# A change to a kernel

A Trainium2 kernel in raw Bass. Each change is traced through the code before it is run; then its result is given, and at the end why.

## The inputs

From the reference program:

~~~python
kernel_name = 'mk_gnn_resnorm_d2_gnn_r64_06a3cc'
~~~

The reference program's inputs, by name, type and shape:

~~~text
x: float32 [100000, 128]
src: int32 [25000]
dst: int32 [25000]
L0_gnn_W_msg: float32 [256, 128]
L0_gnn_b_msg: float32 [128]
L0_gnn_W_upd: float32 [256, 128]
L0_gnn_b_upd: float32 [128]
L1_gnn_W: float32 [128, 128]
L1_gnn_att_src: float32 [1, 4, 32]
L1_gnn_att_dst: float32 [1, 4, 32]
~~~

## The kernel

This version passes the check below. Parts that the changes do not touch are left out, as marked.

~~~python
from contextlib import ExitStack
import numpy as np
import concourse.bass as bass
from concourse import mybir
F32, BF16, F16, I32 = mybir.dt.float32, mybir.dt.bfloat16, mybir.dt.float16, mybir.dt.int32
ALU = mybir.AluOpType
ACT = mybir.ActivationFunctionType
AX = mybir.AxisListType
P = 128
EPS = 1e-5
ROOT_EPS = EPS ** 0.5
SLOPE = 0.2
BIG = 1e30
TINY = 1e-30
ROUND = 1.5 * 2.0 ** 30
NO_ROW = 1e6
LATE, LATE_COLS = 18, 196
SOFT_BACK1 = 2
SOFT_MAX = 10
SOFT_BACK2 = 15
SOFT_EXP = 18
# ... lines 22 to 28 stand in the diff
    E = src.shape[0]
    H, HD = att_src.shape[1], att_src.shape[2]
    T = -(-E // P)
    ST = 4
    NV = T // ST
    J = 4
    GROUP = P * J
# ... lines 36 to 42 stand in the diff
    D0 = C0 + NV + len(C_MORE)
    D_DENSE = NG - D0
    assert D_DENSE < NV
    assert D == P and T == NV * ST and N == FULL * GROUP + TAIL * J and NG == 4 * NV
    assert T * P - E < T and NV % 4 == 1
    NU = T // 2
    A_LOOK, A_NU = 8, 40
    EARLY = P - LATE
    LP = 126
# ... lines 52 to 61 left out
    with ExitStack() as ctx:
        def sb(name, shape, dt=F32):
            return ctx.enter_context(nc.sbuf_tensor(name, shape, dt))
        def sem(name):
            return ctx.enter_context(nc.semaphore(name))
        def sems(name, n):
            return [sem(f"{name}{k}") for k in range(n)]
        bank = ctx.enter_context(nc.psum_tensor("bank", [P, 8, 512], F32))
        rows = sb("rows", [P, T, D])
# ... lines 71 to 83 left out
        first_end = sb("first_end", [P, T])
# ... lines 85 to 88 left out
        first_w = sb("first_w", [P, H])
        first_bn = sb("first_bn", [P, 6])
        first_mv = sb("first_mv", [P, 6])
        deg = sb("deg", [P, T])
        src_half = sb("src_half", [P, T])
        count_t = sb("count_t", [P, T])
        look = sb("look", [P, 2, T + 1], F16)
        first_half = sb("first_half", [P, 1])
        ends = sb("ends", [P, 2])
# ... lines 98 to 103 stand in the diff
        keys16 = hA.rearrange("p h t -> p (h t)")[:, 0:T].bitcast(F16)
        diff16 = hA.rearrange("p h t -> p (h t)")[:, T:T + P // 2].bitcast(F16)
        src_b2 = hB.rearrange("p h t -> p (h t)")[:, 0:4 * P].rearrange("p (k c) -> p k c", k=2)
        ge = hB.rearrange("p h t -> p (h t)")[:, 4 * P:6 * P].bitcast(F16).rearrange("p (k c) -> p k c", k=2)
        carry4 = sb("carry4", [P, H])
        carry_row = sb("carry_row", [P, D])
        carry_deg = sb("carry_deg", [P, 1])
        carry_from = sb("carry_from", [P, P])
# ... lines 112 to 149 left out
        first_x1, first_h, first_sum, first_out = [y_e[:, 1, k * D:(k + 1) * D] for k in range(4)]
        first_self = x1_t[:, 0:D]
# ... lines 152 to 164 left out
        src_loaded, dst_loaded, w_loaded = sem("src_loaded"), sem("dst_loaded"), sem("w_loaded")
        att_loaded = sem("att_loaded")
        pool_const = sem("pool_const")
        keys_made, look_pe, look_ready, src_cols_saved = sem("keys_made"), sem("look_pe"), sem("look_ready"), sem("src_cols_saved")
        src_b_landed, ge_made, look_made, found = sems("src_b_landed", 4), sem("ge_made"), sem("look_made"), sem("found")
        code_made, q_made_rows = sem("code_made"), sem("q_made_rows")
        masks_made, masks_chain = sem("masks_made"), sem("masks_chain")
        setup_dve, setup_pe, weights_ready = sem("setup_dve"), sem("setup_pe"), sem("weights_ready")
        x_loaded, out_stored = sems("x_loaded", 4), sems("out_stored", 4)
        xt_made, xt_ready, yz_made = sem("xt_made"), sem("xt_ready"), sem("yz_made")
        stats_done, q_made, s_made, out_ready = sem("stats_done"), sem("q_made"), sem("s_made"), sem("out_ready")
        root_done, ms_made, root_o_done = sem("root_done"), sem("ms_made"), sem("root_o_done")
        src_landed, src_saved, scanned = sems("src_landed", 4), sems("src_saved", 2), sem("scanned")
        a1_made, at_ready, a2_made, ysrc_made = sem("a1_made"), sem("at_ready"), sem("a2_made"), sem("ysrc_made")
        carry_made, carry_ready, carry_done = sem("carry_made"), sem("carry_ready"), sem("carry_done")
        dst_landed = sems("dst_landed", 4)
        sums_made, e1_made, et_ready, e2_made = sem("sums_made"), sem("e1_made"), sem("et_ready"), sem("e2_made")
        delta_made, y_made, sq_done, r_made = sem("delta_made"), sem("y_made"), sem("sq_done"), sem("r_made")
        x1_made, e3_made, x1t_ready, e4_made = sem("x1_made"), sem("e3_made"), sem("x1t_ready"), sem("e4_made")
        a_kept = sem("a_kept")
        y_stored, node_stored = sems("y_stored", 2), sems("node_stored", 2)
        h_kept, h_stored = sem("h_kept"), sem("h_stored")
        late_idx_saved, late_idx_loaded = sem("late_idx_saved"), sem("late_idx_loaded")
        late_saved, late_loaded, late_scattered = sem("late_saved"), sem("late_loaded"), sem("late_scattered")
        due_made, h_loaded, first_h_landed, tail_carried = (sem("due_made"), sems("h_loaded", 4), sem("first_h_landed"),
                                                            sem("tail_carried"))
        ys_loaded, ds_landed = sems("ys_loaded", 4), sems("ds_landed", 4)
        sq2_done, c3_made, yt_ready, c4_made = sem("sq2_done"), sem("c3_made"), sem("yt_ready"), sem("c4_made")
        r2_made, h2_made = sem("r2_made"), sem("h2_made")
        alpha_made, soft_dve, soft_pe, soft_act = sem("alpha_made"), sem("soft_dve"), sem("soft_pe"), sem("soft_act")
        weighted, summed = sem("weighted"), sem("summed")
        sums_stored = sems("sums_stored", 4)
        first_x1_landed, first_sum_landed = sem("first_x1_landed"), sem("first_sum_landed")
        first_self_made, first_total, first_chain = sem("first_self_made"), sem("first_total"), sem("first_chain")
        first_root_done, first_fin, first_scattered = sem("first_root_done"), sem("first_fin"), sem("first_scattered")
        node_loaded = sems("node_loaded", 4)
# ... lines 201 to 206 stand in the diff
        def atleast(eng, s, value):
            if not isinstance(value, int) or value > 0:
                eng.wait_ge(s, value)
        def group(g):
            return g, g // 4, g % 4
        def over_steps(g0, step):
            for v in range(NV):
                step(v, v // 4, v % 4, group(g0 + v), v == 0)
        def b_groups(v):
            return [] if v in B_LESS else [group(B0 + v - sum(w < v for w in B_LESS))]
        def over_b_steps(step):
            for v in range(NV):
                step(v, v // 4, v % 4, b_groups(v), v == 0)
        def c_groups(v):
            g = C0 + v + sum(w < v for w in C_MORE)
            return [group(g + k) for k in range(2 if v in C_MORE else 1)]
# ... lines 223 to 228 stand in the diff
            return group(D0 + v - 1) if 0 < v <= D_DENSE else None
        def over_d_steps(step):
            for v in range(NV):
                step(v, v // 4, v % 4, d_group(v), d_prior(v))
        def batch(v):
            return v if v < 2 else 1 + v // 2
        def steps_of(b):
# ... lines 236 to 241 stand in the diff
            n, u, k = g
            return (n - 1, u - 1, 3) if k == 0 else (n - 1, u, k - 1)
        def parts_of(g):
            return TAIL if isinstance(g[0], int) and g[0] == NG - 1 else P
        def prior(g):
            return None if g[0] == 0 else before(g)
        def fills(v):
            return v // 2 + 1
# ... lines 250 to 252 left out
        def h_buf(v):
            return (node if v % 4 < 2 else e_t)[:, v % 2, :]
        def late_buf(k):
            return x_in[:, k, :] if k < 4 else out_st[:, k - 4, :]
        def step_cols(table, v):
            return table[:, bass.ds(v * ST * D, ST * D)]
# ... lines 259 to 261 left out
        def _(sp):
# ... lines 263 to 267 left out
            sp.dma_start(b_rows, b_upd.rearrange("(a d) -> a d", a=1).to_broadcast([P, D])).then_inc(w_loaded, 16)
            sp.dma_start(bm_row, b_msg.rearrange("(a d) -> a d", a=1).to_broadcast([P, D])).then_inc(w_loaded, 16)
# ... lines 270 to 279 left out
            with nc.allow_non_contiguous_dma(reason="the first destination of each partition"):
                sp.dma_start(next_first[0:P - 1, :], dst[T:P * T - T + 1 + 0:T].rearrange("(p t) -> p t", t=1)
                             ).then_inc(dst_loaded, 16)
            def load_x(g):
# ... lines 284 to 290 left out
                else:
                    sp.dma_start(x_in[:, k, :], x_main[bass.ds(n, 1)].rearrange("a p f -> (a p) f")
                                 ).then_inc(x_loaded[k], 16)
            def store_out(g):
# ... lines 295 to 300 left out
                else:
                    sp.dma_start(out_main[bass.ds(n, 1)].rearrange("a p f -> (a p) f"), out_st[:, k, :]
# ... lines 303 to 313 left out
            def load_src(u):
                atleast(sp, ge_made, u - 3)
                if u == 0:
                    sp.wait_ge(src_cols_saved, 32)
                sp.dma_start(src_buf(u), src_cols[2 * u:2 * u + 2, :].rearrange("(a t) p -> a (t p)", a=1
                                                                                ).to_broadcast([P, 2 * P])
                             ).then_inc(src_b_landed[u % 4], 16)
            def step_a(v, i, s, g, first):
# ... lines 322 to 327 left out
                if 0 <= v - A_LOOK + 3 < A_NU:
                    load_src(v - A_LOOK + 3)
# ... lines 330 to 337 left out
            def store_node(v, i, s):
                sp.wait_ge(x1_made, v + 1)
                sp.dma_start(node_rows[:, bass.ds(v * ST * D, ST * D)], node[:, s % 2, :]).then_inc(node_stored[s % 2], 16)
            def store_y(v, s):
                sp.wait_ge(y_made, v + 1)
                sp.dma_start(y_rows[:, bass.ds(v * ST * D, ST * D)], y_e[:, s % 2, :]).then_inc(y_stored[s % 2], 16)
# ... lines 344 to 346 left out
            def step_b(v, i, s, gs, first):
                for g in gs:
# ... lines 349 to 351 left out
                if not first:
# ... lines 353 to 358 left out
            def load_ys(v):
                atleast(sp, c3_made, v - 3)
                atleast(sp, sq2_done, v - 3)
                sp.dma_start(ring[:, v % 4, :], src_rows[:, bass.ds(v * ST * D, ST * D)]).then_inc(ys_loaded[v % 4], 16)
            sp.wait_ge(src_saved[0], 16 * (NV // 2 + 1))
            sp.wait_ge(src_saved[1], 16 * (NV // 2))
            sp.wait_ge(e1_made, NV)
            for v in range(4):
                load_ys(v)
# ... lines 368 to 379 stand in the diff
                    dense(g)
            over_c_steps(step_c)
            sp.wait_ge(node_stored[0], 16 * (NV // 2 + 1))
            sp.wait_ge(node_stored[1], 16 * (NV // 2))
            sp.wait_ge(h_stored, 16 * NV)
            sp.wait_ge(c3_made, NV)
            sp.wait_ge(sq2_done, NV)
            sp.wait_ge(c4_made, NV)
            def load_d(v):
                atleast(sp, total_made, v - 3)
                sp.dma_start(ring[:, v % 4, :], step_cols(node_rows, v)).then_inc(node_loaded[v % 4], 16)
                atleast(sp, parts_made, v - 3)
                sp.dma_start(h_buf(v), step_cols(h_rows, v)).then_inc(h_loaded[v % 4], 16)
            def store_sums(v):
                sp.wait_ge(summed, v * ST + ST)
                sp.dma_start(step_cols(src_rows, v), rows[:, v * ST:(v + 1) * ST, :].rearrange("p a d -> p (a d)")
                             ).then_inc(sums_stored[v % 4], 16)
            def store_late(v):
                sp.wait_ge(fin_made, v + 1)
                sp.dma_start(step_cols(late_rows, v), rows[EARLY:P, v * ST:(v + 1) * ST, :].rearrange("p a d -> p (a d)")
# ... lines 400 to 428 left out
        def _(pool):
# ... lines 430 to 443 left out
            pool.affine_select(out=head_mask, in_=head_mask, compare_op=ALU.is_ge, fill=0.0, base=0,
                               pattern=[[-HD, H]], channel_multiplier=1).then_inc(pool_const, 1)
            pool.wait_ge(pool_const, 6)
            pool.affine_select(out=head_mask, in_=head_mask, compare_op=ALU.is_ge, fill=0.0, base=HD - 1,
                               pattern=[[HD, H]], channel_multiplier=-1).then_inc(pool_const, 1)
# ... lines 449 to 452 left out
            def gather(table, idx, t, dest, landed):
                pool.indirect_dma_start(dest, None, table, bass.IndirectOffsetOnAxis(ap=idx[:, t:t + 1], axis=0)
                                        ).then_inc(landed, 16)
            def tile_of(buf, k, j):
                return buf[:, k, j * D:(j + 1) * D]
# ... lines 458 to 478 left out
            for v in range(NV):
# ... lines 480 to 482 left out
                for j in range(ST):
                    t = v * ST + j
                    pool.indirect_dma_start(tile_of(ring, k, j), None, y_rows.rearrange("p (t d) -> (p t) d", d=D),
                                            bass.IndirectOffsetOnAxis(ap=q_i[:, t:t + 1], axis=0),
# ... lines 487 to 490 left out
            pool.wait_ge(ge_made, NU)
            for dest, table, landed in ((first_x1, node_rows, first_x1_landed), (first_h, h_rows, first_h_landed)):
                pool.indirect_dma_start(dest, None, table.rearrange("p (t d) -> (p t) d", d=D),
                                        bass.IndirectOffsetOnAxis(ap=first_at[:, :], axis=0)).then_inc(landed, 16)
# ... lines 495 to 499 left out
            for v in range(NV):
                if v == NV - 1:
                    for k in range(4):
                        pool.wait_ge(sums_stored[k], 16 * ((NV - 1 - k) // 4 + 1))
                    pool.indirect_dma_start(first_sum, None, src_rows.rearrange("p (t d) -> (p t) d", d=D),
                                            bass.IndirectOffsetOnAxis(ap=first_at[:, :], axis=0)
                                            ).then_inc(first_sum_landed, 16)
                pool.wait_ge(fin_made, v + 1)
                for j in range(ST):
                    t = v * ST + j
                    pool.indirect_dma_start(out[:, :], bass.IndirectOffsetOnAxis(ap=dst_inner[0:EARLY, t:t + 1], axis=0),
                                            rows[0:EARLY, t, :], None, bounds_check=last_node, oob_is_err=False
                                            ).then_inc(out_scattered, 16)
            pool.wait_ge(late_idx_loaded, 16)
            for k in range(LS):
                pool.wait_ge(late_loaded, 16 * LS)
                for i in range(4 * k, min(4 * k + 4, LT)):
                    pool.indirect_dma_start(out[:, :], bass.IndirectOffsetOnAxis(ap=late_i[0:LP, i:i + 1], axis=0),
# ... lines 518 to 520 left out
            pool.indirect_dma_start(out[:, :], bass.IndirectOffsetOnAxis(ap=first_write[:, :], axis=0), first_out, None,
# ... lines 522 to 526 left out
        def _(pe):
# ... lines 528 to 569 left out
            def transpose4(b, buf):
                for j in range(ST):
                    mm = pe.transpose(bank[:, b, j * P:(j + 1) * P], buf[:, j * D:(j + 1) * D], ident[:, :])
# ... lines 573 to 598 left out
            def look_bank(u):
                return (6 if u < A_NU else 4) + u % 2
            def look_up(u):
                pe.wait_ge(ge_made, u + 1)
                atleast(pe, found, u - 1)
                if u == 0:
                    pe.wait_ge(look_ready, 2)
                if u == A_NU:
                    pe.wait_ge(a_kept, NV)
                for a in range(2):
                    c = a * (T + 4)
                    pe.matmul(bank[:, look_bank(u), c:c + T + 1], ge[:, u % 2, a * P:(a + 1) * P], look[:, 0, :],
                              start=True, stop=False)
                    mm = pe.matmul(bank[:, look_bank(u), c:c + T + 1], ge[:, u % 2, a * P:(a + 1) * P], look[:, 1, :],
                                   start=False, stop=True)
                mm.then_inc(look_made, 1)
            def step_a(v, i, s, g, first):
# ... lines 616 to 620 left out
                if 0 <= v - A_LOOK < A_NU:
                    look_up(v - A_LOOK)
# ... lines 623 to 632 left out
            def e2(v, s):
                pe.wait_ge(et_ready, v + 1)
                atleast(pe, y_made, v)
                if v == 0:
                    pe.wait_ge(found, A_NU)
# ... lines 638 to 647 left out
                    pe.wait_ge(carry_done, 1)
                transpose4(4, node[:, k, :]).then_inc(e3_made, 1)
            def e4(v):
                pe.wait_ge(x1t_ready, v + 1)
                for j in range(ST):
                    mm = pe.matmul(bank[:, 4 + j // 2, (j % 2) * HB:(j % 2 + 1) * HB], x1_t[:, j * P:(j + 1) * P],
                                   w_ha[:, :], start=True, stop=True)
                mm.then_inc(e4_made, 1)
# ... lines 656 to 669 stand in the diff
            pe.wait_ge(carry_ready, 1)
# ... lines 671 to 676 stand in the diff
                pe.wait_ge(soft_dve, count)
                pe.matmul(region, lhsT, rhs, start=True, stop=True).then_inc(soft_pe, 1)
            def c3(v, k):
                pe.wait_ge(ds_landed[v % 4], 16 * ST * (v // 4 + 1))
                atleast(pe, yt_ready, v)
                transpose4(1, ring[:, v % 4, :]).then_inc(c3_made, 1)
            def c4(v, k):
                pe.wait_ge(yt_ready, v + 1)
                atleast(pe, h2_made, v)
                if v == 0:
                    pe.wait_ge(soft_dve, SOFT_BACK1 + 1)
                for j in range(ST):
                    mm = pe.matmul(bank[:, 6 + j // 2, (j % 2) * HA:(j % 2 + 1) * HA], e_t[:, k, j * P:(j + 1) * P],
                                   w_ha[:, 0:HA], start=True, stop=True)
                mm.then_inc(c4_made, 1)
            def step_c(v, i, s, gs, first):
                g = gs[0]
# ... lines 694 to 704 stand in the diff
                if first:
                    soft_matmul(SOFT_BACK1, back_from[:, :], hA[:, :, 0], bank[:, 6, 0:H])
                else:
                    c4(v - 1, (s + 1) % 2)
            over_c_steps(step_c)
            make_yz(LAST_C)
            c3(NV - 1, (NV - 1) % 2)
            c4(NV - 1, (NV - 1) % 2)
            pe.wait_ge(h2_made, NV)
            soft_matmul(SOFT_MAX, ones_f[:, :], rest, bank[:, 1, :])
            soft_matmul(SOFT_BACK2, back_from[:, :], hA[:, :, 0], bank[:, 4, 0:H])
            soft_matmul(SOFT_SUM, carry_from[:, :], hA[:, :, T - 1], bank[:, 5, 0:H])
            soft_matmul(SOFT_BACK3, back_from[:, :], hA[:, :, 0], bank[:, 6, 0:H])
# ... lines 718 to 721 left out
            def total_terms(v, s):
                pe.wait_ge(parts_made, v + 1)
                pe.matmul(bank[:, 4 + s, :], ident[:, :], self_term[:, v % 2, :], start=False, stop=False)
                pe.wait_ge(summed, v * ST + ST)
                pe.matmul(bank[:, 4 + s, :], ident[:, :], rows[:, v * ST:(v + 1) * ST, :].rearrange("p a d -> p (a d)"),
                          start=False, stop=True).then_inc(total_made, 1)
            def step_d(v, i, s, g, done):
# ... lines 729 to 732 left out
                if v == 0:
                    pe.wait_ge(soft_dve, SOFT_W)
# ... lines 735 to 737 left out
            pe.matmul(bank[:, 1, 0:D], carry_from[:, :], rows[:, T - 1, :], start=True, stop=False).then_inc(tail_carried, 1)
            pe.wait_ge(first_x1_landed, 16)
            pe.matmul(bank[:, 1, 0:D], ident[:, :], first_x1, start=False, stop=False)
            pe.wait_ge(first_self_made, 1)
            pe.matmul(bank[:, 1, 0:D], ident[:, :], first_self, start=False, stop=False)
# ... lines 743 to 745 left out
        def _(act):
            def mean_square(out1, in_, squares_to):
                return nc.scalar.activation(squares_to, in_, ACT.Square, scale=float(D) ** -0.5, accum_out=out1)
            def dense_stats(g):
                n, u, k = g
                parts = parts_of(g)
                for half in range(2):
                    act.wait_ge(yz_made, 2 * n + half + 1)
                    for j in range(2):
                        last = mean_square(q_z[0:parts, half, j:j + 1], bank[0:parts, YZ_BANK + half, j * 256:j * 256 + 256],
                                           squares[0:parts, half, j, :])
                    last.then_inc(stats_done, 1)
# ... lines 758 to 761 left out
            def keep_a1(v, k):
                act.wait_ge(a1_made, v + 1)
                atleast(act, a2_made, v - 1)
                nc.scalar.copy(e_t[:, k, :], bank[:, 1, :]).then_inc(at_ready, 1)
            def keep_ysrc(v, i, s):
                act.wait_ge(a2_made, v + 1)
                atleast(act, src_saved[s % 2], 16 * (fills(v) - 1))
                nc.scalar.copy(y_src[:, s % 2, :], bank[:, 4, :]).then_inc(ysrc_made, 1)
            def step_a(v, i, s, g, first):
# ... lines 771 to 777 left out
            def keep_e1(v, k):
# ... lines 779 to 782 left out
                nc.scalar.copy(e_t[:, k, :], bank[:, 1, :]).then_inc(et_ready, 1)
            def keep_e3(v):
                act.wait_ge(e3_made, v + 1)
                atleast(act, e4_made, v)
                nc.scalar.copy(x1_t[:, :], bank[:, 4, :]).then_inc(x1t_ready, 1)
            def edge_squares(v, rows_of, used, done):
                atleast(act, used, v)
                for j in range(ST):
                    last = mean_square(ms_e[:, j:j + 1], rows_of[:, j * D:(j + 1) * D], squares_e[:, j, :])
                last.then_inc(ms_made, 1)
                act.wait_ge(ms_made, v + 1 if done is sq_done else v + 1 + NV)
                nc.scalar.activation(root_e[:, :], ms_e[:, :], ACT.Sqrt, bias=eps_col[:, 1:2]).then_inc(done, 1)
            def keep_h(v):
# ... lines 796 to 799 left out
                nc.scalar.copy(h_st.rearrange("p (b j c) -> p b j c", b=2, j=2),
                               bank[:, 4:6, 0:2 * HB].rearrange("p b (j c) -> p b j c", c=HB)[:, :, :, 0:D]).then_inc(h_kept, 1)
            def step_b(v, i, s, gs, first):
                if v >= 2:
                    keep_h(v - 2)
                for g in gs:
                    dense_stats(prior(g))
                if not first:
# ... lines 808 to 817 left out
            def keep_c3(v, k):
                act.wait_ge(c3_made, v + 1)
                atleast(act, c4_made, v - 1)
                nc.scalar.copy(e_t[:, k, :], bank[:, 1, :]).then_inc(yt_ready, 1)
            def step_c(v, i, s, gs, first):
                if not first:
                    keep_c3(v - 1, (s + 1) % 2)
                for g in gs:
# ... lines 826 to 832 left out
            act.wait_ge(soft_dve, SOFT_EXP)
            nc.scalar.activation(hB[:, :, :], hB[:, :, :], ACT.Exp).then_inc(soft_act, 1)
            act.wait_ge(soft_dve, SOFT_EXP2)
            nc.scalar.activation(hC[:, :, :], hC[:, :, :], ACT.Exp).then_inc(soft_act, 1)
            nc.scalar.activation(eps_col[:, 3:4], eps_col[:, 0:1], ACT.Sqrt, bias=eps_col[:, 1:2])
            def keep_xt_d(g):
# ... lines 839 to 844 left out
                nc.scalar.copy(dst4, src4).then_inc(xt_ready, 1)
# ... lines 846 to 850 left out
            def finish(v):
                act.wait_ge(norm_ready, batch(v) + 1)
                act.wait_ge(sums_stored[v % 4], 16 * (v // 4 + 1))
                if v < NV - 1:
                    act.wait_ge(summed, v * ST + ST + 1)
                else:
                    act.wait_ge(tail_carried, 1)
                for j in range(ST):
# ... lines 859 to 867 stand in the diff
                    dense_stats(done)
                if v in (1, 2):
                    finish(v - 1)
                if v < 2:
                    root(v)
                elif v >= 4 and v % 2 == 0:
                    root(batch(v - 1))
            act.wait_ge(c4_made, NV)
# ... lines 876 to 886 left out
        def _(dve):
            v_ = nc.vector
            chain = {"setup": 0, "masks": 0, "soft": 0, "first": 0}
# ... lines 890 to 897 left out
            def make_masks():
# ... lines 899 to 922 left out
                mask_step(v_.tensor_tensor(first_end[:, :], in_first[:, :], is_last[:, :], ALU.mult))
                mask_step(v_.tensor_reduce(first_n[:, 1:2], first_end[:, :], AX.X, ALU.add))
# ... lines 925 to 931 left out
            def make_weights():
# ... lines 933 to 973 left out
                for bias, blocks in ((bias_yz, (0, 1)), (bias_y, (0, 0)), (bias_c, (2, 2))):
                    for c, m in enumerate(blocks):
                        last = v_.tensor_copy(bias[:, :].rearrange("p (a c) -> p a c", a=2)[:, :, c * D:(c + 1) * D],
                                              acc_b[:, m * D:(m + 1) * D].rearrange("p (u d) -> p u d", u=1
                                                                                    ).to_broadcast([P, 2, D]))
                last.then_inc(weights_ready, 1)
# ... lines 980 to 990 left out
            def finish_half(g, half):
# ... lines 992 to 1000 left out
                s2 = s_z[0:parts, half, :].rearrange("p (j u) -> p j u", u=1).to_broadcast([parts, 2, D])
                o2 = out_st[0:parts, k, half * 2 * D:(half + 1) * 2 * D].rearrange("p (j d) -> p j d", j=2)
                v_.tensor_tensor(o2, z2, s2, ALU.mult).then_inc(out_ready, 1)
            def scan_tile(v, s, j):
                t = v * ST + j
                got = bank[:, 5, j * D:(j + 1) * D]
                if isinstance(t, int) and t == 0:
                    v_.tensor_copy(rows[:, 0, :], got).then_inc(scanned, 1)
                    return
                dve.wait_ge(scanned, t)
                v_.scalar_tensor_tensor(rows[:, bass.ds(t, 1), :].rearrange("p a d -> p (a d)"),
                                        rows[:, bass.ds(t - 1, 1), :].rearrange("p a d -> p (a d)"),
                                        same[:, bass.ds(t, 1)], got, ALU.mult, ALU.add).then_inc(scanned, 1)
# ... lines 1014 to 1032 left out
            def reached(u):
                dve.wait_ge(src_b_landed[u % 4], 16 * (u // 4 + 1))
                atleast(dve, look_made, u - 1)
                v_.tensor_scalar(ge[:, u % 2, :], src_buf(u), first_half[:, :], None, ALU.is_gt).then_inc(ge_made, 1)
            def find(u):
                b = (6 if u < A_NU else 4) + u % 2
                dve.wait_ge(look_made, u + 1)
                both = bank[:, b, 0:2 * (T + 4)].rearrange("p (a t) -> p a t", a=2)
                c = 2 * u % 16
                v_.tensor_copy(counted[:, c:c + 2].rearrange("p (a t) -> p a t", t=1), both[:, :, T:T + 1])
                for a in range(2):
                    t = 2 * u + a
                    last = v_.scalar_tensor_tensor(both[:, a, 0:T], both[:, a, 0:T], src_half[:, t:t + 1], count_t[:, :],
                                                   ALU.is_equal, ALU.mult, accum_out=place[:, c + a:c + a + 1])
                last.then_inc(found, 1)
            def name_rows(m):
                t0, t1 = 8 * m, min(8 * m + 8, T)
                w = t1 - t0
                c = t0 % 16
                dve.wait_ge(found, t1 // 2)
                v_.tensor_scalar(miss[:, 0:w], place[:, c:c + w], 0.0, NO_ROW, ALU.is_equal, ALU.mult)
                v_.scalar_tensor_tensor(code[:, 0:w], counted[:, c:c + w], float(T), place[:, c:c + w], ALU.mult, ALU.add
                                        ).then_inc(code_made, 1)
                dve.wait_ge(code_made, m + 1)
                v_.scalar_tensor_tensor(q_i[:, t0:t1], code[:, 0:w], float(-T - 1), miss[:, 0:w], ALU.add, ALU.add
                                        ).then_inc(q_made_rows, 1)
            def step_a(v, i, s, g, first):
# ... lines 1060 to 1067 left out
                if 0 <= u + 1 < A_NU:
                    reached(u + 1)
                if 0 <= u - 1 < A_NU:
                    find(u - 1)
# ... lines 1072 to 1081 left out
            def col(buf, t):
                return buf[:, bass.ds(t, 1)]
            def row(t):
                return rows[:, bass.ds(t, 1), :].rearrange("p a d -> p (a d)")
            def make_sums(v, i, s):
                k = 0
                atleast(dve, y_made, v)
                for j in range(ST):
                    t = v * ST + j
                    last = v_.scalar_tensor_tensor(delta[:, k, j * D:(j + 1) * D], carry_row[:, :], col(in_first, t), row(t),
                                                   ALU.mult, ALU.add)
                last.then_inc(sums_made, 1)
            def make_delta(v, s):
# ... lines 1095 to 1097 left out
                for j in range(ST):
                    c = slice(j * D, (j + 1) * D)
                    last = v_.scalar_tensor_tensor(delta[:, 0, c], bank[:, 7, c],
                                                   col(deg, v * ST + j), delta[:, 0, c], ALU.mult, ALU.add)
                last.then_inc(delta_made, 1)
# ... lines 1103 to 1107 left out
            def make_x1(v, k, stored):
# ... lines 1109 to 1113 left out
                for j in range(ST):
                    c = slice(j * D, (j + 1) * D)
                    last = v_.tensor_scalar(node[:, k, c], y_e[:, k, c], r_e[:, j:j + 1], None, ALU.mult)
                last.then_inc(x1_made, 1)
# ... lines 1118 to 1124 left out
            def step_b(v, i, s, gs, first):
                for g in gs:
                    keep_xt(g)
                make_sums(v, i, s)
                if not first:
# ... lines 1130 to 1132 left out
                for g in gs:
# ... lines 1134 to 1141 left out
            def soft(ins, wait=True):
                chain["soft"] += 1
                ins.then_inc(soft_dve, 1)
                if wait:
                    dve.wait_ge(soft_dve, chain["soft"])
            def heads(buf):
                return buf[:, :, :]
            def bc(mask):
                return mask[:, :].rearrange("p (u t) -> p u t", u=1).to_broadcast([P, H, T])
            def back_scan(buf, first_value):
                for h in range(H):
                    last = v_.tensor_tensor_scan(buf[:, h, ::-1], not_last[:, ::-1], buf[:, h, ::-1], 0.0, ALU.mult, ALU.add)
                return last
            def add_carry(buf, mask, op=ALU.add):
                for h in range(H):
                    last = v_.scalar_tensor_tensor(buf[:, h, :], mask[:, :], carry4[:, h:h + 1], buf[:, h, :], ALU.mult, op)
                return last
            pen_last, pen_same, pen_first = node_a[:, 0, :], node_a[:, 1, :], node_a[:, 2, :]
            def spread_terms():
                dve.wait_ge(a_kept, NV)
                soft(v_.tensor_tensor(heads(hA), node_a[:, H:2 * H, :], bc(is_last), ALU.mult))
                soft(back_scan(hA, None), wait=False)
                assert chain["soft"] == SOFT_BACK1
                dve.wait_ge(soft_dve, chain["soft"])
                dve.wait_ge(soft_pe, 1)
                soft(v_.tensor_copy(carry4[:, :], bank[:, 6, 0:H]))
                soft(add_carry(hA, in_tail))
                soft(v_.tensor_tensor(heads(hC), node_a[:, 0:H, :], node_a[:, H:2 * H, :], ALU.add))
                soft(v_.scalar_tensor_tensor(heads(hC), heads(hC), SLOPE, heads(hC), ALU.mult, ALU.max))
# ... lines 1171 to 1173 left out
                soft(v_.tensor_tensor(heads(hE), heads(hC), pen_last.rearrange("p (u t) -> p u t", u=1).to_broadcast([P, H, T]),
# ... lines 1175 to 1179 left out
            def keep_h2(v, k):
# ... lines 1181 to 1185 left out
                for b in range(2):
                    last = v_.tensor_tensor(edge_a[:, :, bass.ds(v * ST + 2 * b, 2)],
                                            bank[:, 6 + b, 0:2 * HA].rearrange("p (j c) -> p c j", j=2)[:, D:HA, :],
                                            r_e[:, 2 * b:2 * b + 2].rearrange("p (u j) -> p u j", u=1
                                                                              ).to_broadcast([P, H, 2]), ALU.mult)
                last.then_inc(h2_made, 1)
            def alpha_add(v):
                now = bass.ds(v * ST, ST)
                dve.wait_ge(h2_made, v + 1)
                v_.tensor_tensor(hD[:, :, now], edge_a[:, :, now], hA[:, :, now], ALU.add).then_inc(alpha_made, 1)
            def alpha_leaky(v):
                now = bass.ds(v * ST, ST)
                dve.wait_ge(alpha_made, 3 * v + 1)
                v_.scalar_tensor_tensor(hD[:, :, now], hD[:, :, now], SLOPE, hD[:, :, now], ALU.mult, ALU.max
                                        ).then_inc(alpha_made, 1)
            def alpha_max(v):
# ... lines 1202 to 1213 stand in the diff
                if not first:
# ... lines 1215 to 1224 stand in the diff
                for g in gs[1:]:
                    keep_xt(g)
                    finish_dense(prior(g))
                if first:
# ... lines 1229 to 1240 stand in the diff
            for v in (NV - 2, NV - 1):
                alpha_add(v)
                alpha_leaky(v)
                alpha_max(v)
            dve.wait_ge(alpha_made, 3 * NV)
            for h in range(H):
                last = v_.tensor_tensor_scan(hB[:, h, :], pen_same, hE[:, h, :], -BIG, ALU.add, ALU.max)
            soft(last)
            for h in range(H):
                last = v_.tensor_scalar(rest[:, h * P:(h + 1) * P], ident[:, :], hB[:, h, T - 1:T], None, ALU.mult)
            soft(last, wait=False)
# ... lines 1252 to 1256 left out
            dve.wait_ge(soft_pe, 2)
            soft(v_.tensor_tensor(part.rearrange("p (h q) -> p h q", h=H), bank[:, 1, :].rearrange("p (h q) -> p h q", h=H),
                                  junk[:, :].rearrange("p (u q) -> p u q", u=1).to_broadcast([P, H, P]), ALU.add))
            soft(v_.tensor_reduce(carry4[:, :], part.rearrange("p (h q) -> p h q", h=H), AX.X, ALU.max))
            for h in range(H):
                last = v_.scalar_tensor_tensor(hE[:, h, :], pen_first, carry4[:, h:h + 1], hB[:, h, :], ALU.add, ALU.max)
            soft(last)
            soft(v_.tensor_tensor(heads(hA), heads(hE), bc(is_last), ALU.mult))
            soft(back_scan(hA, None), wait=False)
            assert chain["soft"] == SOFT_BACK2
            dve.wait_ge(soft_dve, chain["soft"])
            dve.wait_ge(soft_pe, 3)
            soft(v_.tensor_copy(carry4[:, :], bank[:, 4, 0:H]))
            soft(add_carry(hA, in_tail))
            soft(v_.tensor_tensor(heads(hB), heads(hD), heads(hA), ALU.subtract), wait=False)
            assert chain["soft"] == SOFT_EXP
            soft(v_.tensor_tensor(heads(hC), heads(hC), heads(hA), ALU.subtract))
            soft(v_.tensor_scalar(heads(hC), heads(hC), 0.0, None, ALU.min), wait=False)
            assert chain["soft"] == SOFT_EXP2
            dve.wait_ge(soft_act, 1)
            for h in range(H):
                last = v_.tensor_tensor_scan(hA[:, h, :], same[:, :], hB[:, h, :], 0.0, ALU.mult, ALU.add)
            soft(last, wait=False)
            assert chain["soft"] == SOFT_SUM
            dve.wait_ge(soft_dve, chain["soft"])
            dve.wait_ge(soft_pe, 4)
            soft(v_.tensor_copy(carry4[:, :], bank[:, 5, 0:H]))
            soft(add_carry(hA, in_first))
            dve.wait_ge(soft_act, 2)
            soft(v_.scalar_tensor_tensor(heads(hD), heads(hA), TINY, heads(hC), ALU.max, ALU.add))
            soft(v_.reciprocal(heads(hD), heads(hD)))
            soft(v_.tensor_tensor(heads(hA), heads(hD), bc(is_last), ALU.mult))
            soft(back_scan(hA, None), wait=False)
            assert chain["soft"] == SOFT_BACK3
            dve.wait_ge(soft_dve, chain["soft"])
# ... lines 1292 to 1314 stand in the diff
                if isinstance(t, int) and t == 0:
                    v_.tensor_copy(junk[:, 0:1], ident[:, 0:1]).then_inc(summed, 1)
                    return
                dve.wait_ge(summed, t)
                v_.scalar_tensor_tensor(row(t), row(t - 1), col(same, t), row(t), ALU.mult, ALU.add).then_inc(summed, 1)
# ... lines 1320 to 1329 stand in the diff
                if v >= 2:
                    dve.wait_ge(mv_made, batch(v - 2) + 1)
                for j in range(ST):
                    last = v_.bn_stats(bn6[:, k, j, :], bank[:, 4 + s % 4, j * D:(j + 1) * D])
                last.then_inc(stats_made, 1)
            def moments_of(b):
                k = halves_of(b)
                dve.wait_ge(stats_made, steps_of(b)[-1] + 1)
# ... lines 1338 to 1382 left out
                    finish_half(done, 1)
                if not is_end(v):
                    weight(v + 1)
            weight(0)
            over_d_steps(step_d)
            scales(batch(NV - 2))
            norms(NV - 1, NV - 1)
            moments_of(batch(NV - 1))
# ... lines 1391 to 1399 stand in the diff
            v_.tensor_tensor(first_mv[:, 1:2], first_bn[:, 2:3], first_bn[:, 5:6], ALU.add)
            first_step(v_.tensor_tensor(first_mv[:, 5:6], first_bn[:, 1:2], first_bn[:, 4:5], ALU.subtract))
            first_step(v_.scalar_tensor_tensor(first_mv[:, 5:6], first_mv[:, 5:6], 0.25, first_mv[:, 5:6], ALU.mult, ALU.mult))
            first_step(v_.scalar_tensor_tensor(first_mv[:, 1:2], first_mv[:, 1:2], 1.0 / D, first_mv[:, 5:6], ALU.mult, ALU.add),
                       wait=False)
            dve.wait_ge(first_root_done, 1)
            first_step(v_.reciprocal(first_mv[:, 3:4], first_mv[:, 2:3]))
            first_step(v_.scalar_tensor_tensor(first_mv[:, 4:5], first_mv[:, 0:1], -0.5, first_mv[:, 3:4], ALU.mult, ALU.mult),
# ... lines 1408 to 1432 left out
~~~

## The check

Each version is built for the chip and then run in the instruction-level simulator with its race detector on. The run must end, and the outputs must be finite and agree with the reference within bounds. A version can fail by a data race, a semaphore race, a deadlock, NaN or inf, wrong values, a read of memory that it has not written, or a refusal by the build. The simulator fills memory that was never written with NaN and refuses most reads of bytes that still belong to an earlier tile.

## Change 1, to the kernel above

~~~diff
--- before.py
+++ after.py
@@ -22,7 +22,7 @@
 SOFT_EXP2 = 20
 SOFT_SUM = 21
 SOFT_BACK3 = 27
-SOFT_W = 31
+SOFT_W = 30
 def build(nc, x, src, dst, w_msg, b_msg, w_upd, b_upd, w_att, att_src, att_dst, out, y_rows, src_rows, node_rows, h_rows, src_cols,
           late_rows, late_idx):
     N, D = x.shape
@@ -36,7 +36,7 @@
     FULL = N // GROUP
     TAIL = (N - FULL * GROUP) // J
     NG = FULL + 1
-    C_MORE = range(30, NV, 2)
+    C_MORE = range(2, NV, 5)
     B_LESS = range(3, NV - 4, 5)
     B0 = NV
     C0 = B0 + NV - len(B_LESS)
@@ -98,6 +98,7 @@
         heads_all = sb("heads_all", [P, 8 * H, T])
         node_a = heads_all[:, 0:2 * H, :]
         edge_a, hA, hB, hC, hD, hE = [heads_all[:, k * H:(k + 1) * H, :] for k in range(2, 8)]
+        edge_w, self_w = [buf.rearrange("p h t -> p (h t)").rearrange("p (t h) -> p t h", h=H) for buf in (hE, hD)]
         dst_i, dst_read, dst_write, iota_i = [hE[:, k, :].bitcast(I32) for k in range(4)]
         key_h, key_hi, key_lo, ones_t = [hD[:, k, :] for k in range(4)]
         src_t = hC.rearrange("p h t -> p (h t)")[:, 0:2 * P]
@@ -201,6 +202,7 @@
         parts_made, total_made, moments, norm_ready, fin_made = (sem("parts_made"), sem("total_made"), sem("moments"),
                                                                 sem("norm_ready"), sem("fin_made"))
         diff_made, m_sq_made = sem("diff_made"), sem("m_sq_made")
+        w_kept = sem("w_kept")
         stats_made, mv_made, rstd_made = sem("stats_made"), sem("mv_made"), sem("rstd_made")
         out_scattered = sem("out_scattered")
         XT_BANK, YZ_BANK = 0, 2
@@ -223,6 +225,9 @@
         def over_c_steps(step):
             for v in range(NV):
                 step(v, v // 4, v % 4, c_groups(v), v == 0)
+        def searches(v):
+            a, b = [min(A_NU + w + (w + 2) // 3, NU) for w in (v, v + 1)]
+            return range(a, b)
         def d_group(v):
             return group(D0 + v) if v < D_DENSE else None
         def d_prior(v):
@@ -236,6 +241,13 @@
             return range(b, b + 1) if b < 2 else range(2 * b - 2, min(2 * b, NV))
         def halves_of(b):
             return slice(steps_of(b)[0] % 2, steps_of(b)[-1] % 2 + 1)
+        W_STEPS = 6
+        w_slot = bank[:, 1, D:D + 2 * W_STEPS * 2 * ST * H].rearrange("p (s k c) -> p s k c", s=2, k=2)
+        def w_cols(k, v):
+            if v < W_STEPS:
+                return (edge_w, self_w)[k][:, v * ST:(v + 1) * ST, :].rearrange("p j (h u) -> p (j h) u", u=1)
+            a = v % W_STEPS * ST * H
+            return w_slot[:, v // W_STEPS % 2, k, a:a + ST * H].rearrange("p (g u) -> p g u", u=1)
         def is_end(v):
             return isinstance(v, int) and v == NV - 1
         def before(g):
@@ -368,12 +380,12 @@
             store_h(NV - 1)
             sp.wait_ge(y_stored[0], 16 * (NV // 2 + 1))
             sp.wait_ge(y_stored[1], 16 * (NV // 2))
-            for u in range(A_NU, A_NU + 4):
-                load_src(u)
+            for v in range(3):
+                for u in searches(v):
+                    load_src(u)
             def step_c(v, i, s, gs, first):
-                for u in (A_NU + 2 * v + 2, A_NU + 2 * v + 3):
-                    if v > 0 and u < NU:
-                        load_src(u)
+                for u in searches(v + 3):
+                    load_src(u)
                 if v > 0 and v + 3 < NV:
                     load_ys(v + 3)
                 for g in gs:
@@ -656,14 +668,15 @@
             def step_b(v, i, s, gs, first):
                 for g in gs:
                     transpose_x(g)
+                if v >= 2:
+                    e4(v - 2)
+                for g in gs:
                     make_yz(prior(g))
                 e2(v, s)
                 if not first:
                     e3(v - 1, (s + 1) % 2)
                 if not is_end(v):
                     e1(v + 1, i, s + 1)
-                if not first:
-                    e4(v - 1)
             e1(0, 0, 0)
             pe.wait_ge(scanned, T)
             pe.wait_ge(ysrc_made, NV)
@@ -671,6 +684,7 @@
             pe.matmul(bank[:, 5, 0:D], carry_from[:, :], rows[:, T - 1, :], start=True, stop=True)
             pe.matmul(bank[:, 5, D:D + 1], carry_from[:, :], deg[:, T - 1:T], start=True, stop=True).then_inc(carry_made, 1)
             over_b_steps(step_b)
+            e4(NV - 2)
             e3(NV - 1, (NV - 1) % 2)
             e4(NV - 1)
             def soft_matmul(count, lhsT, rhs, region):
@@ -694,11 +708,11 @@
                 transpose_x(g)
                 if not first:
                     c3(v - 1, (s + 1) % 2)
-                if A_NU + 2 * v < NU:
-                    look_up(A_NU + 2 * v)
+                for u in searches(v)[0:1]:
+                    look_up(u)
                 make_yz(prior(g))
-                if A_NU + 2 * v + 1 < NU:
-                    look_up(A_NU + 2 * v + 1)
+                for u in searches(v)[1:2]:
+                    look_up(u)
                 for g in gs[1:]:
                     transpose_x(g)
                     make_yz(prior(g))
@@ -859,9 +873,23 @@
                     last = nc.scalar.activation(rows[:, v * ST + j, :], bank[:, 4 + v % 4, j * D:(j + 1) * D], ACT.Identity,
                                                 bias=shift[:, v % 2, j:j + 1], scale=rstd[:, v % 2, j:j + 1])
                 last.then_inc(fin_made, 1)
+            def keep_weights(c):
+                if c == 1:
+                    act.wait_ge(soft_dve, SOFT_W + 1)
+                    act.wait_ge(soft_pe, 2)
+                if c >= 3:
+                    act.wait_ge(weighted, W_STEPS * (c - 1))
+                    act.wait_ge(parts_made, W_STEPS * (c - 1))
+                n = min(W_STEPS * ST, T - c * W_STEPS * ST)
+                for k, kept in enumerate((edge_w, self_w)):
+                    last = nc.scalar.copy(w_slot[:, c % 2, k, 0:n * H],
+                                          kept[:, c * W_STEPS * ST:c * W_STEPS * ST + n, :].rearrange("p t h -> p (t h)"))
+                last.then_inc(w_kept, 1)
             def step_d(v, i, s, g, done):
                 if g is not None:
                     keep_xt_d(g)
+                if v == 2 or (v > W_STEPS and v % W_STEPS == 3 and (v // W_STEPS + 1) * W_STEPS < NV):
+                    keep_weights(v // W_STEPS + 1)
                 if v >= 5:
                     finish(v - 3)
                 if done is not None:
@@ -1202,12 +1230,15 @@
                 now = bass.ds(v * ST, ST)
                 dve.wait_ge(alpha_made, 3 * v + 2)
                 v_.tensor_tensor(hE[:, :, now], hE[:, :, now], hD[:, :, now], ALU.max).then_inc(alpha_made, 1)
+            def end_of_four(u):
+                if u % 4 == 3 or u == NU - 1:
+                    name_rows(u // 4)
             def step_c(v, i, s, gs, first):
                 g = gs[0]
-                u0 = A_NU + 2 * v
+                now, later = searches(v), searches(v + 1)
                 if first:
-                    reached(u0)
-                    reached(u0 + 1)
+                    for u in now:
+                        reached(u)
                 if v >= 2:
                     alpha_add(v - 2)
                 keep_xt(g)
@@ -1215,10 +1246,11 @@
                     make_r2(v - 1)
                 if v >= 2:
                     alpha_leaky(v - 2)
-                if u0 < NU:
-                    find(u0)
-                    if u0 + 2 < NU:
-                        reached(u0 + 2)
+                for u in now[0:1]:
+                    find(u)
+                    end_of_four(u)
+                for u in later[0:1]:
+                    reached(u)
                 if v >= 2:
                     alpha_max(v - 2)
                 finish_dense(prior(g))
@@ -1229,12 +1261,11 @@
                     spread_terms()
                 else:
                     keep_h2(v - 1, (s + 1) % 2)
-                if u0 < NU:
-                    find(u0 + 1)
-                    if u0 + 3 < NU:
-                        reached(u0 + 3)
-                    if v % 2 == 1 or u0 + 2 == NU:
-                        name_rows((u0 + 1) // 4)
+                for u in now[1:2]:
+                    find(u)
+                    end_of_four(u)
+                for u in later[1:2]:
+                    reached(u)
             over_c_steps(step_c)
             make_r2(NV - 1)
             keep_h2(NV - 1, (NV - 1) % 2)
@@ -1292,23 +1323,23 @@
             dve.wait_ge(soft_pe, 5)
             soft(v_.tensor_copy(carry4[:, :], bank[:, 6, 0:H]))
             soft(add_carry(hA, in_tail))
-            soft(v_.tensor_tensor(heads(hE), heads(hB), heads(hA), ALU.mult))
-            soft(v_.tensor_scalar(heads(hE), heads(hE), 1.0, None, ALU.add))
+            soft(v_.tensor_tensor(edge_w.rearrange("p t h -> p h t"), heads(hB), heads(hA), ALU.mult))
             assert chain["soft"] == SOFT_W
-            soft(v_.tensor_tensor(heads(hC), heads(hC), heads(hA), ALU.mult))
-            soft(v_.tensor_scalar(heads(hC), heads(hC), 1.0, None, ALU.add))
+            soft(v_.tensor_tensor(self_w.rearrange("p t h -> p h t"), heads(hC), heads(hA), ALU.mult))
             def first_step(ins, wait=True):
                 chain["first"] += 1
                 ins.then_inc(first_chain, 1)
                 if wait:
                     dve.wait_ge(first_chain, chain["first"])
             def first_weights():
-                soft(v_.tensor_tensor(heads(hB), heads(hC), bc(first_end), ALU.mult))
+                soft(v_.tensor_tensor(heads(hB), self_w.rearrange("p t h -> p h t"), bc(first_end), ALU.mult))
                 first_step(v_.tensor_reduce(first_w[:, :], heads(hB), AX.X, ALU.add))
             def weight(v):
-                r = rows[:, bass.ds(v * ST, ST), :].rearrange("p j (h c) -> p j h c", c=HD)
-                w = hE[:, :, bass.ds(v * ST, ST)].rearrange("p h (j u) -> p j h u", u=1).to_broadcast([P, ST, H, HD])
-                v_.tensor_tensor(r, r, w, ALU.mult).then_inc(weighted, 1)
+                r = rows[:, bass.ds(v * ST, ST), :].rearrange("p j (h c) -> p (j h) c", c=HD)
+                if v >= W_STEPS:
+                    dve.wait_ge(w_kept, v // W_STEPS)
+                w = w_cols(0, v).to_broadcast([P, ST * H, HD])
+                v_.scalar_tensor_tensor(r, w, 1.0, r, ALU.add, ALU.mult).then_inc(weighted, 1)
             def edge_sum(v, j):
                 t = v * ST + j
                 dve.wait_ge(weighted, v + 1)
@@ -1320,10 +1351,10 @@
             def self_part(v, s):
                 k = s % 2
                 dve.wait_ge(h_loaded[v % 4], 16 * (v // 4 + 1))
-                hd = h_buf(v).rearrange("p (j h c) -> p j h c", h=H, c=HD)
-                w = hC[:, :, bass.ds(v * ST, ST)].rearrange("p h (j u) -> p j h u", u=1).to_broadcast([P, ST, H, HD])
-                v_.tensor_tensor(self_term[:, k, :].rearrange("p (j h c) -> p j h c", h=H, c=HD), hd, w, ALU.mult
-                                 ).then_inc(parts_made, 1)
+                hd = h_buf(v).rearrange("p (g c) -> p g c", c=HD)
+                w = w_cols(1, v).to_broadcast([P, ST * H, HD])
+                v_.scalar_tensor_tensor(self_term[:, k, :].rearrange("p (g c) -> p g c", c=HD), w, 1.0, hd, ALU.add, ALU.mult
+                                        ).then_inc(parts_made, 1)
             def norms(v, s):
                 k = s % 2
                 dve.wait_ge(total_made, v + 1)
@@ -1391,9 +1422,9 @@
             scales(batch(NV - 1))
             first_weights()
             dve.wait_ge(first_h_landed, 16)
-            v_.tensor_tensor(first_self.rearrange("p (h c) -> p h c", c=HD), first_h.rearrange("p (h c) -> p h c", c=HD),
-                             first_w[:, :].rearrange("p (h u) -> p h u", u=1).to_broadcast([P, H, HD]), ALU.mult
-                             ).then_inc(first_self_made, 1)
+            v_.scalar_tensor_tensor(first_self.rearrange("p (h c) -> p h c", c=HD),
+                                    first_w[:, :].rearrange("p (h u) -> p h u", u=1).to_broadcast([P, H, HD]), 1.0,
+                                    first_h.rearrange("p (h c) -> p h c", c=HD), ALU.add, ALU.mult).then_inc(first_self_made, 1)
             dve.wait_ge(first_total, 1)
             first_step(v_.bn_stats(first_bn[:, :], bank[:, 1, 0:D]))
             v_.tensor_tensor(first_mv[:, 0:1], first_bn[:, 1:2], first_bn[:, 4:5], ALU.add)
~~~

### Trace

1. The hunks, in order.
 - `SOFT_W` 31→30.
 - `C_MORE` becomes `range(2, NV, 5)`.
 - `edge_w`, `self_w` are (t h) views of hE and hD.
 - New semaphore `w_kept`.
 - `searches(v)` schedules the C-phase look-ups.
 - `w_slot` in bank 1 and `w_cols`.
 - SP: `load_src` follows `searches(v + 3)`.
 - PE B: `e4` moves a step later (banks 4, 5).
 - PE C: look-ups follow `searches`.
 - ACT D: `keep_weights` copies weights into bank 1.
 - DVE C: find, reached and name_rows are rescheduled.
 - DVE D: the +1 moves into `scalar_tensor_tensor`, for weight, self_part and the first row.

2. Sizes. `NV % 4 == 1` and `LATE_COLS = 196` fit T=196, NV=49, NU=98. A bank of `[P, H, P]` holding 512 floats gives H=4, HD=32. The old C_MORE, 30..48 by 2, has 10 entries; the new one, 2,7,..,47, also has 10. D0 is therefore unchanged and the groups remain consecutive. Closed.

3. Does `searches` cover 40..97 once? v=0: {40,41}; v=1: {42}; v=2: {43}; v=3: {44,45}; v=6: {48,49}; v=42: a=40+42+14=96, b=98, so {96,97}; then empty. Each step has at most two, so `[0:1]` and `[1:2]` cover all. Closed.

4. Can the look-ups deadlock?
 - DVE step 0: reached(40), reached(41), find(40), reached(42), find(41). reached(42) waits look_made≥41, which look_up(40) supplies.
 - From a one-search step {43} to {44,45}: find(43), reached(44), reached(45). The last waits look_made≥44, already met by look_up(43).
 - PE look_up(u) waits ge_made u+1, made one DVE step earlier, and found≥u-1, which for u≥42 frees bank 4+u%2.
 - name_rows runs at u=43, 47, ..., 95 and 97. For m=24, t1/2=98 finds are needed and 98 exist.
 Counts close.

5. Are row numbers named before the gathers need them? PE `c3(v-1)` in step v needs name_rows((v-1)//2). At v=43 that is searches through 87, with 97 already found; at v=42 it is 83 against 95. No cycle appears. The pool's wait in that loop is left out.

6. SP. It preloads 40..43; step 0 loads 44 and 45, waiting ge_made≥41 and 42, which come from DVE's two opening `reached` calls. Step 1 loads 46 and waits ge_made≥43, the DVE step 0 `reached(42)`. In general SP step v waits for the DVE work of step v-1. `load_ys(v+3)` already waits c3_made≥v, a PE event of step v, so x for that group must already be loaded. No dependency on later SP work shows, though `dense` is left out.

7. B-phase `e4`. Previously e4(v-1) ended step v; now e4(v-2) follows the transposes of step v. In bank 4 the sequence e4(v-2), e3(v-1), e4(v-1) is unchanged. ACT `keep_h(v-2)` in step v waits for e4(v-2), whose x1t_ready comes from ACT's keep of e3(v-2), one step back. The tail e4(NV-2), e3(NV-1), e4(NV-1) keeps that order. The interior waits of e3 are left out. No visible failure.

8. The softmax count. SOFT_BACK3=27, copy 28, add_carry 29, edge_w 30: the assertion holds. self_w is 31, and `act.wait_ge(soft_dve, SOFT_W + 1)` is 31. hE was last read in building the maxima; hD held the reciprocal, read by `hA = hD * is_last` and waited. Both views are written completely before being read. Whether another D-phase buffer aliases hD is not printed.

9. Values. `(w + 1.0) * r` equals the old `(alpha + 1) * r`. first_w is now the bare alpha at first_end, and the +1 comes later. If first_end is empty in a partition, the old factor was 0 and the new is 1. That matters only for a partition whose first segment has no end there, which has no finished first row; the first_write lines are left out.

10. Shapes. `w_slot` spans 2·6·2·16=384 columns, 128..511, inside bank 1, and c=96. Weight operands are [P,16,32] with a broadcast last dim; in0 is PSUM and in1 SBUF, so VectorE has at most one PSUM tensor input. ACT writes fp32 to PSUM. Legal. For c=8, n=min(24,4)=4, enough for v=48.

11. Semaphores of the slots. keep_weights runs at v=2 (c=1), 9 (c=2), 15 (c=3), ..., 45 (c=8). weight(6), in DVE step 5, waits w_kept≥1; weight(48) waits ≥8. self_part(v) follows weight(v) on the same queue. c=3 overwrites slot 1 after weighted≥12 and parts_made≥12, so v=6..11 are done. c=2 takes slot 0, not used before because v<6 reads SBUF. Bytes are ordered and there is no cycle.

12. Are the accesses ordered by bank as well? Both slots lie in bank 1. ACT step 9 runs keep_weights(2), which has neither the `c == 1` nor the `c >= 3` waits. It writes bank 1, columns 128..319. At that time DVE may be in weight(9), weight(10) or self_part(9), reading slot 1, columns 320..511 of the same bank, on all 128 partitions. No printed line orders these two. ACT reaches step 9 after finish(5), in step 8, which waits on norm_ready for an early batch; DVE need not be out of v=6..11, and it cannot pass weight(12) without w_kept≥2. So the two engines are driven into the bank together.

13. Does a later wait repair it? For c=3 the waits cover v<12, but v=12..17 read slot 0 while ACT writes slot 1. At step 15 DVE is about there. The pattern repeats through c=8. The Trainium skill's PSUM page says that a ScalarE write and a VectorE read on one bank and quadrant collide even at disjoint columns, raise PSUM_COLLISION, and that colliding readers mostly get wrong data. Byte ordering by slot therefore does not suffice.

14. The PE tail on bank 1, columns 0:D. It follows total_terms(48), which waits parts_made and summed, so the DVE reads of w_slot are over. `start=True` clears written bits, not data. This one closes. The DVE read of bank 1 after SOFT_MAX precedes count 31, so c=1 is ordered too.

15. Weighing. Search schedule, e4 order, counts, shapes and arithmetic hold in the printed lines. The one visible fault is the ACT write of one half of bank 1 against the DVE read of the other half, first met at keep_weights(2). At byte level it is clean, so a detector that compares only bytes would let it through. The forecast is a bank conflict, with real doubt about whether the check sees it.

Verdict before the run: it fails with a data race (chance of passing: 46 in 100).

### Result

The version failed with a data race.

~~~text
PsumBankConflict: PSUM bank conflict (core 0): Activation WRITE(bank) and the earlier DVE READ(bank) both use PSUM bank 1, partitions 0-31, and nothing orders them: the earlier instruction is DVE instruction #2940 and engine Activation is only synchronized with DVE instructions through #2937.
Prior Instruction I-21041 : DVE TensorScalarPtr wait:S[w_kept]>=1 out=[dt.float32@rows_set+4608:[[25088, 128], [1, 512]]] in=[dt.float32@bank_set+880:[[4096, 128], [1, 16], [0, 32]], 1, dt.float32@rows_set+4608:[[25088, 128], [1, 512]]] op0=AluOpType.add reverse0=False op1=AluOpType.mult reverse1=False apply_transpose=False is_tensor_scalar_addr=False is_scalar_tensor_tensor=True is_tensor_tensor_scan=False negate_second_output=False  update:S[weighted]++1
Current Instruction I-14325 : ACT TensorCopy out=[dt.float32@bank_set+640:[[4096, 128], [1, 96]]] in=[dt.float32@heads_all_set+5680:[[6272, 128], [1, 96]]] 
~~~

## Trying a fix

Step 12 found it. `rows_set+4608` is `weight(9)`, reading slot 1 at `bank_set+880`; `bank_set+640` is `keep_weights(2)` writing slot 0, both in bank 1. DVE #2940 lies past #2937. Each copy needs earlier bank reads finished and later reads held back.

~~~diff
--- before.py
+++ after.py
@@ -878,7 +878,7 @@
                     act.wait_ge(soft_dve, SOFT_W + 1)
                     act.wait_ge(soft_pe, 2)
-                if c >= 3:
-                    act.wait_ge(weighted, W_STEPS * (c - 1))
-                    act.wait_ge(parts_made, W_STEPS * (c - 1))
+                if c >= 2:
+                    act.wait_ge(weighted, W_STEPS * (c - 1) + 3)
+                    act.wait_ge(parts_made, W_STEPS * (c - 1) + 3)
                 n = min(W_STEPS * ST, T - c * W_STEPS * ST)
                 for k, kept in enumerate((edge_w, self_w)):
@@ -887,8 +887,8 @@
                 last.then_inc(w_kept, 1)
             def step_d(v, i, s, g, done):
+                if v == 2 or (v > W_STEPS and v % W_STEPS == 3 and (v // W_STEPS + 1) * W_STEPS < NV):
+                    keep_weights(v // W_STEPS + 1)
                 if g is not None:
                     keep_xt_d(g)
-                if v == 2 or (v > W_STEPS and v % W_STEPS == 3 and (v // W_STEPS + 1) * W_STEPS < NV):
-                    keep_weights(v // W_STEPS + 1)
                 if v >= 5:
                     finish(v - 3)
@@ -1338,5 +1338,5 @@
                 r = rows[:, bass.ds(v * ST, ST), :].rearrange("p j (h c) -> p (j h) c", c=HD)
                 if v >= W_STEPS:
-                    dve.wait_ge(w_kept, v // W_STEPS)
+                    dve.wait_ge(w_kept, (v + 3) // W_STEPS)
                 w = w_cols(0, v).to_broadcast([P, ST * H, HD])
                 v_.scalar_tensor_tensor(r, w, 1.0, r, ALU.add, ALU.mult).then_inc(weighted, 1)
~~~

At v = 9, 15, ..., 45 ACT copies after `self_part(v - 1)`, and `weight(v)` waits for that copy, so bank 1 changes hands both ways; v = 48 still waits for 8. `weight(v)` ends DVE step v - 1, and the copy now opens ACT step v. The risk is a cycle through left-out waits in earlier steps, or a fault in the search schedule that this one hid; both look less likely than a pass. Chance of passing: 82 in 100.

The patched version passed the check.

The pass confirms that waits of `W_STEPS * (c - 1) + 3` on ACT and `(v + 3) // W_STEPS` on DVE order the copies and reads of bank 1; the patched version was not run on a chip. This is a cure. It gives up the overlap of slot fills after the first with DVE's reads of the other slot. That `self_part(v - 1)` comes before `weight(v)` was a guess at left-out lines when the patch was written. The pass bears it out, because in the other order `weight(9)` and the copy of c=2 would wait for each other. Moving `keep_weights` before `keep_xt_d` was not tested alone.

## Why change 1 failed

The rule is order per bank and quadrant, whatever the columns; it comes from the message and from the Trainium skill's PSUM page. Before the change DVE read its weights from hE and hC in SBUF, so no ACT write into bank 1 stood beside those reads.

A chip would be harmed wherever the accesses overlap. The PSUM page measures a collision error (status 1004) even at disjoint columns. A colliding read mostly returns wrong data, while a write colliding only with a read landed intact.

The trace in hindsight. Step 12 decided it. Step 13 applies the same rule to c=3; the message does not reach that copy, but the patch orders it as well.

Step 4 is false for u=40 and 41 in "made one DVE step earlier": the opening `reached` calls of DVE step 0 make those, in the same step. This is harmless, since they precede the finds of that step. Step 8 is loose in "hE was last read in building the maxima": the last read before `edge_w` is `v_.tensor_tensor(heads(hA), heads(hE), bc(is_last), ALU.mult)`, which begins to spread the finished maxima back. This is harmless, since `soft` waits follow.

The first result settles step 15's doubt: the check does compare banks. The pass of the patched version shows no second fault in the search schedule or the `e4` order. Steps 5, 6, 7, 9 and 14 leaned on left-out lines.

To carry over. When a change moves double-buffered data into PSUM, with ScalarE filling one half and VectorE reading the other, check whether both halves lie in one bank and quadrant; byte-disjoint slots there still need the two engines ordered for every fill, including the fill that the slot-reuse waits skip.
